# A change to a kernel

A Trainium2 kernel in raw Bass. Each change is traced through the code before it is run; then its result is given, and at the end why.

## The inputs

The reference program's inputs, by name, type and shape:

~~~text
x: float32 [16, 128, 256]
fside_S2_0: float32 [128]
ctx_2048: float32 [16, 128, 256]
L0_attn_W_Q: float32 [16, 256, 128]
L0_attn_b_Q: float32 [16, 128]
L0_attn_W_K: float32 [16, 256, 128]
L0_attn_b_K: float32 [16, 128]
L0_attn_W_V: float32 [16, 256, 128]
L0_attn_b_V: float32 [16, 128]
L0_attn_W_O: float32 [16, 128, 256]
L0_attn_b_O: float32 [256]
L0_xattn_k: float32 [16, 256]
L0_ffn_gate_w: float32 [16, 256]
L0_ffn_expert_gate_up: float32 [16, 352, 256]
L0_ffn_expert_down: float32 [16, 256, 176]
L0_ffn_shared_gate_up: float32 [1408, 256]
L0_ffn_shared_down: float32 [256, 704]
L0_ffn_shared_gate_vec: float32 [1, 256]
~~~

## The kernel

This version passes the check below. Parts that the changes do not touch are left out, as marked.

~~~python
import numpy as np
import concourse.bass as bass
from concourse import mybir
from contextlib import ExitStack
F32 = mybir.dt.float32
F32R = mybir.dt.float32r
ALU = mybir.AluOpType
ACT = mybir.ActivationFunctionType
AX = mybir.AxisListType
BATCH, SEQ, D = 16, 128, 256
HEADS, DH = 16, 128
PAIRS = HEADS // 2
GB = 4
GROUPS = BATCH // GB
GT = GB * SEQ
CH = D // 128
PW = 6 * 128
QE, QO, KE, KO, VV = 0, 128, 256, 384, 512
# ... lines 19 to 21 left out
WRING = 3
W_AT = [p % WRING for p in range(PAIRS)]
# ... lines 24 to 26 left out
RANKS = 8
FILTERS = SEQ // RANKS
EXPERTS, TOPK, INTER, SHARED = 16, 4, 176, 704
# ... lines 30 to 36 left out
FILL = 7 * 4 * 128
# ... lines 38 to 52 left out
def decoder(nc, x_in, wqkv_in, bqk_in, bv_in, wo_in, bo_in, trig_in, mask_in, ident_in,
            ctx_in, ctxt_in, skip_in, toep_in, same_in, gate_in, gue_in, gus_in, down_in, downs_in,
            count_in, route_in, out):
    rows_dram = nc.dram_tensor("xs", (ROWS, XW), F32, kind="Internal").ap()
    sums_dram = [nc.dram_tensor(f"sums{i}", (TOKENS + 128, D), F32, kind="Internal").ap() for i in range(YBUFS)]
    w_dram = nc.dram_tensor("w_dram", (PAIRS, 2, 128, CH, PW), F32, kind="Internal").ap()
    with ExitStack() as ctx:
        def sb(name, shape, dt=F32, c=ctx):
            return c.enter_context(nc.sbuf_tensor(name, shape, dt))
# ... lines 62 to 65 left out
        banks = [bank(f"bank{i}") for i in range(8)]
# ... lines 67 to 110 left out
        before = sb("before", [128, EXPERTS])
# ... lines 112 to 114 left out
        tctx = ExitStack()
        w_hi = sb("w_hi", [128, WRING, CH, PW], F32R, tctx)
        w_lo = sb("w_lo", [128, WRING, CH, PW], F32R, tctx)
        xt_hi = sb("xt_hi", [128, CH, GT], F32R, tctx)
        xt_lo = sb("xt_lo", [128, CH, GT], F32R, tctx)
        xhat = sb("xhat", [128, GB, D], c=tctx)
        trig = sb("trig", [128, 2, GB, SEQ], c=tctx)
# ... lines 122 to 128 stand in the diff
        z_t = [sb(f"z_t{h}", [128, GB, SEQ], c=tctx) for h in range(2)]
        wo = sb("wo", [128, HEADS, D], c=tctx)
        bqk = sb("bqk", [128, PAIRS, 4], c=tctx)
        bv = sb("bv", [128, HEADS], c=tctx)
        bo = sb("bo", [128, D], c=tctx)
        mask = sb("mask", [128, SEQ], c=tctx)
        negmax = sb("negmax", [128, 2, GB], c=tctx)
        total = sb("total", [128, 2, GB], c=tctx)
        rtotal = sb("rtotal", [128, 2, GB], c=tctx)
        zeros = sb("zeros", [128, 4, XW], c=tctx)
        tctx.close()
        proj = banks[0:2]
        score = banks[2:4]
        pt_bank, zt_bank = banks[4], banks[5]
        qk_bank = [proj[0], proj[1], pt_bank, proj[0]]
        v_bank = [proj[1], pt_bank]
# ... lines 145 to 150 left out
        v_t = sb("v_t", [128, CH * GB, SEQ], c=xctx)
        kctx = ExitStack()
        th_early = sb("th_early", [128, CH, GT], F32R, kctx)
        tl_early = sb("tl_early", [128, CH, GT], F32R, kctx)
# ... lines 155 to 204 left out
        wo_loaded = sem("wo_loaded")
# ... lines 206 to 219 left out
        qk_used = sem("qk_used")
        rot_dve = sem("rot_dve")
        rot_pool = sem("rot_pool")
        v_ready = sem("v_ready")
        v_taken = sem("v_taken")
        s_ready = sem("s_ready")
        s_taken = sem("s_taken")
# ... lines 227 to 230 left out
        pt_ready = sem("pt_ready")
        pt_taken = sem("pt_taken")
        zt_ready = sem("zt_ready")
# ... lines 234 to 238 left out
        conv_loaded = sem("conv_loaded")
# ... lines 240 to 270 left out
        tl_done = sem("tl_done")
# ... lines 272 to 310 left out
        y_stored = [sem(f"y_stored{i}") for i in range(YBUFS)]
        diag_ready, spread, spread_taken, matched, id_ready = [sem(n) for n in ("diag_ready", "spread", "spread_taken", "matched", "id_ready")]
# ... lines 313 to 318 stand in the diff
                    step(g, p, lambda k, g=g, p=p: g > 0 or p >= k, g == 0)
            for p in range(3):
                step(GROUPS, p, lambda k, p=p: p < k, False)
        @block.sync
        def _(sp):
            sp.dma_start(x[:, 0:GB, :], x_in[:, 0:GB, :]).then_inc(x_in_sem[0], 16)
            sp.dma_start(ident[:], ident_in).then_inc(ident_loaded, 16)
            def keep(p):
                sp.wait_ge(w_hi_done, 2 * p + 2)
                sp.wait_ge(w_lo_done, 2 * p + 2)
                sp.dma_start(w_dram[p, 0], w_hi[:, W_AT[p]].bitcast(F32)).then_inc(w_stored[W_AT[p]], 16)
                sp.dma_start(w_dram[p, 1], w_lo[:, W_AT[p]].bitcast(F32)).then_inc(w_stored[W_AT[p]], 16)
            def fill(n):
                rows = rows_dram[n * FILL:(n + 1) * FILL, :].rearrange("(n p r) d -> p n r d", p=128, r=4)
                sp.dma_start(rows, zeros[:].unsqueeze(1).to_broadcast([128, FILL // 512, 4, XW])).then_inc(zero_filled, 16)
            n = 0
            for p in range(PAIRS):
# ... lines 336 to 341 left out
                if p == 0:
                    sp.dma_start(bqk[:], bqk_in).then_inc(small_loaded, 16)
                    sp.dma_start(trig[:], trig_in).then_inc(small_loaded, 16)
# ... lines 345 to 355 stand in the diff
                    sp.dma_start(ctxg[:], ctx_in[:, 0:GB, :]).then_inc(ctx_loaded, 16)
                    sp.dma_start(c_t[:], ctxt_in[0]).then_inc(ctxt_loaded, 16)
# ... lines 358 to 366 left out
            keep(PAIRS - 1)
            for g in range(1, GROUPS):
                for p in range(PAIRS):
                    at = W_AT[p]
                    if g == 1 and W_NTH[p] == 0:
                        sp.wait_ge(w_stored[at], 32 * W_USES[at])
                    sp.wait_ge(v_ready, 2 * (PAIRS * (g - 1) + W_BEFORE[p] + 1))
# ... lines 374 to 376 left out
                    sp.dma_start(w_hi[:, at].bitcast(F32), w_dram[p, 0]).then_inc(w_loaded[at], 16)
                    sp.dma_start(w_lo[:, at].bitcast(F32), w_dram[p, 1]).then_inc(w_loaded[at], 16)
                    if g == 1:
                        fill(p + 4)
                    if g == 2 and p < YBUFS:
                        rows = sums_dram[p].rearrange("(n p) d -> p n d", p=128)
                        sp.dma_start(rows, zeros[:, 0, 0:D].unsqueeze(1).to_broadcast([128, TOKENS // 128 + 1, D])).then_inc(sums_zero, 16)
# ... lines 384 to 386 left out
            sp.wait_ge(v_ready, 2 * PAIRS * GROUPS)
# ... lines 388 to 414 left out
            for j in range(BATCH // 2):
                for i in range(YBUFS):
                    rows = sums_dram[i][j * 256:(j + 1) * 256, :]
                    sp.dma_start(ys[j][:, i], rows.rearrange("(b p) d -> p b d", b=2)).then_inc(ys_loaded[j], 16)
# ... lines 419 to 426 left out
        def _(pe):
# ... lines 428 to 430 left out
            def product3(o, parts):
                n = len(parts)
                for i, (lh, ll, rh, rl) in enumerate(parts):
                    nc.tensor.matmul(o, lh, rh, start=(i == 0), stop=False)
                    nc.tensor.matmul(o, lh, rl, start=False, stop=False)
                    last = nc.tensor.matmul(o, ll, rh, start=False, stop=(i == n - 1))
                return last
            def token_turn(n):
                g, routed = TURNS[n]
                if routed:
                    pe.wait_ge(xh_ready, GB * (g + 1))
                else:
                    pe.wait_ge(xs_ready, GB * (g + 1))
                for c in range(CH):
                    for b in range(GB):
                        src = xh[:, b, c * 128:(c + 1) * 128] if routed else again[:, b, c * 128:(c + 1) * 128]
                        last = nc.tensor.transpose(banks[c][:, b * 128:(b + 1) * 128], src, ident[:])
                    last.then_inc(tt_ready, 1)
            def token_logits(g, o):
                n = TURN_OF[True][g]
                hi, lo = th[TURN_AT[n]], tl[TURN_AT[n]]
                pe.wait_ge(tl_done, CH * (n + 1))
                if g == 0:
                    pe.wait_ge(gate_lo_done, 1)
                for b in range(GB):
                    t = slice(b * 128, (b + 1) * 128)
# ... lines 457 to 480 left out
                return last
# ... lines 482 to 491 stand in the diff
                    last = nc.tensor.transpose(pt_bank[:, b * 128:(b + 1) * 128],
                                               prob[h][:, b, :], ident[:])
                last.then_inc(pt_ready, 1)
            def weigh_values(s, p, h, first):
                pe.wait_ge(pt_taken, s * 2 - 4 + h + 1)
                if not (first and p == 2 and h == 0):
                    pe.wait_ge(zt_taken, s * 2 - 4 + h)
                if h == 0 and p == 3 and 2 * PAIRS <= s < GROUPS * PAIRS:
                    pe.wait_ge(logit_taken, s // PAIRS - 1)
                if h == 0 and p == 4 and 2 * PAIRS <= s < GROUPS * PAIRS:
                    pe.wait_ge(rank_taken, s // PAIRS - 1)
                for b in range(GB):
                    last = nc.tensor.matmul(zt_bank[:, b * 128:(b + 1) * 128],
                                            v[p % 2][:, b, h * DH:(h + 1) * DH],
                                            prob_t[h][:, b, :], start=True, stop=True)
                last.then_inc(zt_ready, 1)
            def cross_turn_v(h):
                pe.wait_ge(xn_ready, GB * (h + 1))
                for c in range(CH):
                    for b in range(GB):
                        last = nc.tensor.transpose(banks[c][:, b * 128:(b + 1) * 128],
                                                   xn[:, b, c * 128:(c + 1) * 128], ident[:])
                    last.then_inc(vt_ready, 1)
# ... lines 515 to 519 left out
            def cross_conv(h, f, o):
                pe.wait_ge(kv_ready, FILTERS * h + f + 1)
                n = GB * RANKS * RANKS
                k = kv[f % 4][:].rearrange("p n j i -> p (n j i)")
                nc.tensor.matmul(o[:, 0:n], toep[:, f, 0:128], k[:, 0:n], start=True, stop=True)
                nc.tensor.matmul(o[:, n:2 * n], toep[:, f, 128:256], k[:, 0:n], start=True, stop=False)
                nc.tensor.matmul(o[:, n:2 * n], toep[:, f, 0:128], k[:, n:2 * n],
                                 start=False, stop=True).then_inc(y_ready, 1)
            def cross_back(h):
                pe.wait_ge(o_ready, FILTERS * (h + 1))
                for j in range(2):
                    for b in range(2):
                        for c in range(CH):
# ... lines 533 to 563 stand in the diff
                    return
                pe.wait_ge(pt_taken, s * 2 - 2)
# ... lines 566 to 569 left out
                else:
                    f = 4 * (p - 4)
                    cross_conv(h, f + 2, pt_bank)
                    pe.wait_ge(y_taken, FILTERS * h + f + 2)
                    cross_conv(h, f + 3, banks[1])
            def beside_free(g, p, i):
# ... lines 576 to 578 left out
                if h > 0 and p == 2 and i < 2:
                    pe.wait_ge(tl_done, CH * (h - 1) + i + 1)
                if h >= 0 and p == 3:
                    if i == 0:
                        pe.wait_ge(vt_taken, 2 * h + 1)
                    elif i < 3:
                        pe.wait_ge(skip_taken, 2 * h + i)
                if h >= 0 and p >= 4 and i < 3:
# ... lines 587 to 603 stand in the diff
                        if not first and c == 0:
                            pe.wait_ge(qk_used, s * 4)
                        if not first and c == 1:
                            pe.wait_ge(v_taken, s * 2 - 1)
# ... lines 608 to 611 left out
                if live(3):
                    r = (p - 3) % PAIRS
                    pe.wait_ge(zt_taken, s * 2 - 4)
                    if r == 0:
                        if first:
                            pe.wait_ge(wo_loaded, 16)
                        else:
                            pe.wait_ge(acc_taken, g * 2)
                    for b in range(GB):
                        for h in range(2):
                            last = nc.tensor.matmul(
                                acc[b // 2][:, (b % 2) * D:(b % 2 + 1) * D], z_t[h][:, b, :],
# ... lines 624 to 652 stand in the diff
                    if live(0):
                        beside_free(g, p, i)
                        if first and i == 0:
                            pe.wait_ge(w_hi_done, 2 * p + 2)
                            pe.wait_ge(w_lo_done, 2 * p + 2)
                        if not first and i == 0:
                            at = W_AT[p]
                            pe.wait_ge(w_loaded[at], 32 * ((g - 1) * W_USES[at] + W_NTH[p] + 1))
                        if i == 0 and p == 0:
                            pe.wait_ge(xt_hi_done, g * 2 + 2)
                            pe.wait_ge(xt_lo_done, g * 2 + 2)
# ... lines 664 to 670 stand in the diff
                            pe.wait_ge(v_taken, s * 2)
                        elif i == 3:
                            pe.wait_ge(qk_used, s * 4 + 1)
# ... lines 674 to 677 left out
                if p == 1 and g == GROUPS:
                    pe.wait_ge(back_added, 2 * (GROUPS - 1))
                    token_turn(2)
            attention(step)
            def shared_block(blk, o, q):
                f = slice(blk * 128, (blk + 1) * 128)
                return product3_at(o[:], [(gus_hi[:, c, f], gus_lo[:, c, f], th[q][:, c, :], tl[q][:, c, :])
                                       for c in range(CH)])
            def shared_up(k, i):
                n, q = k * SCH + i, SHARED_AT[k]
                if n == 0:
                    pe.wait_ge(gus_lo_done, 1)
                    pe.wait_ge(s_taken, 2 * PAIRS * GROUPS)
                    pe.wait_ge(zt_taken, 2 * PAIRS * GROUPS)
                if i == 0:
                    pe.wait_ge(tl_done, CH * ((2, 3, 5, 4)[k] + 1))
# ... lines 694 to 848 left out
        def _(act):
            def split_hi(n):
                act.wait_ge(raw_loaded[n % 2], 16 * (n // 2 + 1))
                p = n // CH
                if p >= WRING and n % CH == 0:
                    act.wait_ge(w_stored[W_AT[p]], 32 * W_NTH[p])
                    act.wait_ge(v_ready, 2 * (p - WRING) + 2)
                nc.scalar.copy(w_hi[:, W_AT[p], n % CH, :], raw[n % 2][:]).then_inc(w_hi_done, 1)
# ... lines 857 to 866 left out
            def take_turned(dst, h, ready, taken):
                for c in range(CH):
                    act.wait_ge(ready, 2 * h + c + 1)
                    nc.scalar.copy(dst[:, c * GB:(c + 1) * GB, :],
                                   banks[c][:].rearrange("p (b t) -> p b t", b=GB)).then_inc(taken, 1)
            def tokens_high(n):
                for c in range(CH):
# ... lines 874 to 881 left out
                    nc.scalar.copy(th[TURN_AT[n]][:, c, :], banks[c][:]).then_inc(th_done, 1)
            def beside_first(g, p, live):
                if g == 1 and p == 1:
                    act.wait_ge(consts_loaded, 3 * 16)
                    nc.scalar.copy(gate_hi[:], gate[:]).then_inc(gate_hi_done, 1)
                if g > 1 and live(0) and p == 2:
                    tokens_high(g - 2)
# ... lines 889 to 891 left out
            def step(g, p, live, first):
                s = g * PAIRS + p
                def exps(h):
                    act.wait_ge(max_ready, s * 2 - 2 + h + 1)
                    for b in range(GB):
                        last = nc.scalar.activation(prob[h][:, b, :], prob[h][:, b, :], ACT.Exp,
# ... lines 898 to 910 stand in the diff
                        nc.scalar.copy(xt_hi[:, c, :], proj[c][:]).then_inc(xt_hi_done, 1)
                if p == 1 and 1 < g < GROUPS:
                    root((g - 2) * GB, (g - 1) * GB)
                if first and p < PAIRS - 1:
                    split_hi(2 * p + 2)
                    split_hi(2 * p + 3)
                beside_first(g, p, live)
                if p == 1 and g == GROUPS:
                    root((g - 2) * GB, (g - 1) * GB)
                if live(2):
                    for i in range(4):
                        h = i % 2
                        if i < 2:
                            act.wait_ge(pt_ready, s * 2 - 4 + h + 1)
                            if live(3):
                                act.wait_ge(zt_ready, s * 2 - 6 + h + 1)
                            nc.scalar.copy(prob_t[h][:], pt_bank[:].rearrange("p (b n) -> p b n", b=GB)).then_inc(pt_taken, 1)
                        else:
                            act.wait_ge(zt_ready, s * 2 - 4 + h + 1)
# ... lines 930 to 933 left out
                            n = 2 * ((p - 2) % PAIRS) + h
                            nc.scalar.activation(z_t[h][:], zt_bank[:].rearrange("p (b n) -> p b n", b=GB),
# ... lines 936 to 941 stand in the diff
                    exps(0)
# ... lines 943 to 948 left out
            def expert_high(lo, hi):
                for e in range(lo, hi):
# ... lines 951 to 953 left out
                    nc.scalar.copy(gue_hi[:, e], gue_raw[:, e]).then_inc(gue_hi_done, 1)
# ... lines 955 to 965 left out
            nc.scalar.copy(gus_hi[:], gus_raw[:]).then_inc(gus_hi_done, 1)
# ... lines 967 to 995 left out
            def slot_high(s):
# ... lines 997 to 999 left out
                nc.scalar.copy(xe_hi[s % 2][:], banks[s % 2][:, 0:D].rearrange("p (c t) -> p c t", c=CH)).then_inc(eh_hi_done, 1)
# ... lines 1001 to 1005 left out
            def slot_turned_take(s):
# ... lines 1007 to 1009 left out
                nc.scalar.copy(eht[s % 2][:], banks[4 + s % 2][:, 0:256].rearrange("p (c t) -> p c t", c=2)).then_inc(eht_taken, 1)
# ... lines 1011 to 1022 left out
        def _(pool):
            nc.gpsimd.memset(zeros[:], 0.0).then_inc(zero_ready, 1)
            def core_step(g, p, live, first):
                s = g * PAIRS + p
                for m in range(2):
                    if live(0):
                        pool.wait_ge(qk_used, s * 4 + 2 * m + 2)
                        if live(1):
                            pool.wait_ge(s_ready, s * 2)
                        pool_rot(m, s)
                    if m == 0 and live(1):
                        pool.wait_ge(rtotal_ready, s * 2 - 1)
                        nc.gpsimd.tensor_tensor(prob[0][:], prob[0][:],
                                                rtotal[:, 0, :].unsqueeze(2).to_broadcast([128, GB, SEQ]),
                                                ALU.mult).then_inc(prob_ready[0], 1)
                        pool.wait_ge(prob_ready[0], s)
                if p == 5 and live(0):
                    pool.wait_ge(small_loaded, SMALL)
                    pool.wait_ge(xhat_ready, g * GB + GB)
                    xg = x[:, g * GB:(g + 1) * GB, :]
                    nc.gpsimd.tensor_tensor(xg, xg, bo[:].unsqueeze(1).to_broadcast([128, GB, D]),
# ... lines 1044 to 1055 stand in the diff
                    at = g * GB * TOPK + n
                    nc.gpsimd.indirect_dma_start(
# ... lines 1058 to 1060 left out
            def cross_skip(h):
                for j in range(2):
                    pool.wait_ge(skip_taken, 2 * h + j + 1)
                    xs = x[:, h * GB + 2 * j:h * GB + 2 * j + 2, :]
                    nc.gpsimd.tensor_tensor(xs, xs, vcs[:, 2 * j:2 * j + 2, :], ALU.add).then_inc(skip_added, 1)
            def cross_kv(h, f):
                u = FILTERS * h + f
                ch = slice(f * RANKS, (f + 1) * RANKS)
                wide = [128, CH * GB, RANKS, RANKS]
# ... lines 1070 to 1076 left out
                nc.gpsimd.tensor_tensor(kv[f % 4][:], c_t[:, :, ch].unsqueeze(3).to_broadcast(wide),
                                        v_t[:, :, ch].unsqueeze(2).to_broadcast(wide), ALU.mult).then_inc(kv_ready, 1)
            def step(g, p, live, first):
                core_step(g, p, live, first)
                if g > 0 and live(0) and 2 <= p < PAIRS - 2:
# ... lines 1082 to 1103 left out
            for s in range(SLOTS):
# ... lines 1105 to 1108 left out
                nc.gpsimd.indirect_dma_start(
                    sums_dram[s % YBUFS], bass.IndirectOffsetOnAxis(ap=token_at[:, s:s + 1], axis=0), ysb[s % YBUFS][:], None,
                    compute_op=ALU.add).then_inc(y_stored[s % YBUFS], 16)
        @block.vector
        def _(dve):
# ... lines 1114 to 1118 left out
            def token_moments(lo, hi):
# ... lines 1120 to 1133 left out
                nc.vector.tensor_scalar(v, mv[:, lo:hi, 1], EPS, None, ALU.add).then_inc(var_ready, 1)
                dve.wait_ge(var_ready, 2 * k + 1)
                nc.vector.reciprocal(n, v).then_inc(var_ready, 1)
            def token_roots(lo, hi):
# ... lines 1138 to 1144 left out
                nc.vector.tensor_scalar(n, n, -0.5, 1.5, ALU.mult, ALU.add).then_inc(newton_done, 1)
# ... lines 1146 to 1148 left out
            def normalise(dst, b, done):
                nc.vector.tensor_scalar(dst, x[:, b, :], mv[:, b, 0:1], rstd[:, b:b + 1],
                                        ALU.subtract, ALU.mult).then_inc(done, 1)
            token_stats(0, GB)
            def split_lo(n):
                dve.wait_ge(w_hi_done, n + 1)
                at = W_AT[n // CH]
                nc.vector.tensor_tensor(w_lo[:, at, n % CH, :], raw[n % 2][:],
                                        w_hi[:, at, n % CH, :].bitcast(F32), ALU.subtract).then_inc(w_lo_done, 1)
            def step(g, p, live, first):
                s = g * PAIRS + p
                if first and p == 0:
                    split_lo(0)
                    split_lo(1)
                if p == 0 and live(0):
                    for c in range(CH):
                        dve.wait_ge(xt_hi_done, g * 2 + c + 1)
                        nc.vector.tensor_tensor(xt_lo[:, c, :], proj[c][:], xt_hi[:, c, :].bitcast(F32),
                                                ALU.subtract).then_inc(xt_lo_done, 1)
                    if first:
                        dve.wait_ge(small_loaded, SMALL)
                if first and p == 6:
                    token_roots(GB, BATCH)
                if p == (1 if g else PAIRS - 1) and g < GROUPS - 1:
                    dve.wait_ge(xt_ready, g * 2 + 2)
# ... lines 1174 to 1182 stand in the diff
                        nc.vector.scalar_tensor_tensor(
                            prob[h][:], score[h][:].rearrange("p (b t) -> p b t", b=GB), SCALE,
                            mask[:].unsqueeze(1).to_broadcast([128, GB, SEQ]), ALU.mult, ALU.add).then_inc(s_taken, 1)
                        dve.wait_ge(s_taken, s * 2 - 2 + h + 1)
                        nc.vector.tensor_reduce(negmax[:, h, :], prob[h][:], AX.X, ALU.max, negate=True).then_inc(max_ready, 1)
# ... lines 1188 to 1191 left out
                for m in range(2):
                    t = turn[m]
                    if live(0):
# ... lines 1195 to 1202 stand in the diff
                                trig[:].rearrange("p a b t -> p a (b t)"), ALU.add, ALU.mult)
                            last.then_inc(qk_used, 1)
                    if live(1):
                        totals(m)
                for m in range(2):
                    t = turn[m]
                    if live(0):
# ... lines 1210 to 1225 stand in the diff
                if p == 2 and g > 0 and live(0):
                    cross_head(g - 1)
                if first and p == 4:
# ... lines 1229 to 1242 left out
            def cross_skip(h, j, o):
                dve.wait_ge(skip_summed, 2 * h + j + 1)
                b = slice(2 * j, 2 * j + 2)
                nc.vector.tensor_tensor(vcs[:, b, :], o[:].rearrange("p (b n) -> p b n", b=2),
                                        ctxg[:, b, :], ALU.mult).then_inc(skip_taken, 1)
            def cross_mult(h, f, o):
                u = FILTERS * h + f
                wide = [128, CH * GB, RANKS, RANKS]
                ch = slice(f * RANKS, (f + 1) * RANKS)
                dve.wait_ge(y_ready, u + 1)
                if u >= 2:
                    dve.wait_ge(o_ready, u - 1)
                nc.vector.tensor_tensor(zc[f % 2][:], o[:].rearrange("p (n j i) -> p n j i", j=RANKS, i=RANKS),
                                        c_t[:, :, ch].unsqueeze(2).to_broadcast(wide), ALU.mult).then_inc(y_taken, 1)
            def cross_sum(h, f):
                u = FILTERS * h + f
                dve.wait_ge(y_taken, u + 1)
                if f == 0 and h:
                    dve.wait_ge(back_ready, 2 * h)
                nc.vector.tensor_reduce(o_t[:, :, f * RANKS:(f + 1) * RANKS], zc[f % 2][:], AX.X, ALU.add).then_inc(o_ready, 1)
            def cross_add(h):
                dve.wait_ge(skip_added, 2 * (h + 1))
                for j in range(2):
                    dve.wait_ge(back_ready, 2 * h + j + 1)
                    xs = x[:, h * GB + 2 * j:h * GB + 2 * j + 2, :]
                    nc.vector.tensor_tensor(xs, banks[j][:].rearrange("p (b n) -> p b n", b=2), xs,
                                            ALU.add).then_inc(back_added, 1)
            def tokens_low(n):
                at = TURN_AT[n]
                for c in range(CH):
                    dve.wait_ge(th_done, CH * n + c + 1)
                    nc.vector.tensor_tensor(tl[at][:, c, :], banks[c][:], th[at][:, c, :].bitcast(F32),
                                            ALU.subtract).then_inc(tl_done, 1)
# ... lines 1276 to 1329 left out
            def route_place(g, bank):
                dve.wait_ge(rank_ready, g + 1)
                nc.vector.tensor_tensor(pos[:], bank[:, 0:GB * EXPERTS].rearrange("p (b e) -> p b e", b=GB),
                                        ebase.unsqueeze(1).to_broadcast([128, GB, EXPERTS]), ALU.add).then_inc(rank_taken, 1)
# ... lines 1334 to 1342 left out
            def slot_table():
                wide = [128, EXPERTS, EXPERTS]
# ... lines 1345 to 1358 left out
                nc.vector.tensor_scalar(slot[:, 1:2], slot[:, 1:2], slot_row, None, ALU.add).then_inc(slot_ready, 1)
# ... lines 1360 to 1377 left out
            def shared_add(k):
                dve.wait_ge(hm_used, SCH * (k + 1))
                for b in range(GB):
                    t = SHARED_OF[k] * GB + b
                    nc.vector.scalar_tensor_tensor(x[:, t, :], banks[6 + b // 2][:, (b % 2) * D:(b % 2 + 1) * D],
                                                   share[:, t:t + 1], x[:, t, :], ALU.mult, ALU.add).then_inc(acc_added, 1)
# ... lines 1384 to 1394 left out
            def expert_low(e):
                dve.wait_ge(gue_hi_done, e + 1)
                nc.vector.tensor_tensor(gue_lo[:, e], gue_raw[:, e], gue_hi[:, e].bitcast(F32), ALU.subtract).then_inc(gue_lo_done, 1)
            def beside(g, p, live):
                h = g - 1
                if g == 1 and p == 1:
                    dve.wait_ge(gate_hi_done, 1)
                    nc.vector.tensor_tensor(gate_lo[:], gate[:], gate_hi[:].bitcast(F32), ALU.subtract).then_inc(gate_lo_done, 1)
# ... lines 1403 to 1417 left out
                if g == GROUPS and p == 1:
                    token_moments(2 * GB, 3 * GB)
                    tokens_normal(2)
# ... lines 1421 to 1428 stand in the diff
                        dve.wait_ge(bo_added, g)
                        xs = x[:, h * GB + 2 * i:h * GB + 2 * i + 2, :]
                        nc.vector.tensor_tensor(xs, acc[i][:].rearrange("p (b n) -> p b n", b=2), xs,
                                                ALU.add).then_inc(acc_taken, 1)
# ... lines 1433 to 1435 left out
                    dve.wait_ge(acc_taken, 2 * g)
                    token_moments(h * GB, (h + 1) * GB)
# ... lines 1438 to 1448 stand in the diff
                    cross_skip(h, 0, banks[1])
# ... lines 1450 to 1455 stand in the diff
                    cross_sum(h, f + 3)
# ... lines 1457 to 1459 left out
            def conv(lo, hi):
                for f in range(lo, hi):
                    cross_mult(GROUPS - 1, f, banks[f % 2])
                    cross_sum(GROUPS - 1, f)
# ... lines 1464 to 1523 left out
            def slot_low(s):
# ... lines 1525 to 1527 left out
                nc.vector.tensor_tensor(xe_lo[s % 2][:], banks[s % 2][:, 0:D].rearrange("p (c t) -> p c t", c=CH),
                                        xe_hi[s % 2][:].bitcast(F32), ALU.subtract).then_inc(eh_lo_done, 1)
# ... lines 1530 to 1647 left out
~~~

## The check

Each version is built for the chip and then run in the instruction-level simulator with its race detector on. The run must end, and the outputs must be finite and agree with the reference within bounds. A version can fail by a data race, a semaphore race, a deadlock, NaN or inf, wrong values, a read of memory that it has not written, or a refusal by the build. The simulator fills memory that was never written with NaN and refuses most reads of bytes that still belong to an earlier tile.

## Change 1, to the kernel above

~~~diff
--- before.py
+++ after.py
@@ -122,7 +122,7 @@
         raw = [sb(f"raw{i}", [128, PW], c=tctx) for i in range(2)]
         turn_all = [sb(f"turn{m}", [128, 4, GT], c=tctx) for m in range(2)]
         turn = [[t[:, i, :] for i in range(4)] for t in turn_all]
-        rot = [[sb(f"rot{m}{h}", [128, GT], c=tctx) for h in range(2)] for m in range(2)]
+        rot = [[sb(f"rot{m}{i}", [128, GT], c=tctx) for i in range(2)] for m in range(2)]
         v = [sb(f"v{i}", [128, GB, 2 * DH], c=tctx) for i in range(2)]
         prob = [sb(f"prob{h}", [128, GB, SEQ], c=tctx) for h in range(2)]
         prob_t = [sb(f"prob_t{h}", [128, GB, SEQ], c=tctx) for h in range(2)]
@@ -313,6 +313,9 @@
         ys_loaded = [sem(f"ys_loaded{j}") for j in range(BATCH // 2)]
         sums_zero = sem("sums_zero")
         block = ctx.enter_context(nc.Block())
+        def value_order(g, p, live):
+            late = live(1) and live(2) and (p in (1, 2) or (g == 0 and p > 2))
+            return (1, 0) if late else (0, 1)
         def attention(step):
             for g in range(GROUPS):
                 for p in range(PAIRS):
@@ -345,11 +348,13 @@
                     sp.dma_start(mask[:], mask_in).then_inc(small_loaded, 16)
                     sp.dma_start(bv[:], bv_in).then_inc(small_loaded, 16)
                     sp.dma_start(bo[:], bo_in.partition_broadcast(128)).then_inc(small_loaded, 16)
+                if p == 1:
+                    sp.dma_start(wo[:], wo_in).then_inc(wo_loaded, 16)
+                if p == 2:
                     for g in range(1, GROUPS):
                         sp.dma_start(x[:, g * GB:(g + 1) * GB, :],
                                      x_in[:, g * GB:(g + 1) * GB, :]).then_inc(x_in_sem[g], 16)
-                    sp.dma_start(wo[:], wo_in).then_inc(wo_loaded, 16)
-                if p == 1:
+                if p == 3:
                     sp.dma_start(skip[:], skip_in).then_inc(skip_loaded, 16)
                     sp.dma_start(same[:], same_in).then_inc(skip_loaded, 16)
                     sp.dma_start(toep[:], toep_in).then_inc(conv_loaded, 16)
@@ -482,10 +487,10 @@
             def project(p, col, o):
                 return product3(o, [(w_hi[:, W_AT[p], c, col:col + 128], w_lo[:, W_AT[p], c, col:col + 128],
                                      xt_hi[:, c, :], xt_lo[:, c, :]) for c in range(CH)])
-            def transpose_probs(s, h, live):
+            def transpose_probs(s, h, live, order):
                 pe.wait_ge(prob_ready[h], s - 1)
                 if h == 0 and live(1):
-                    pe.wait_ge(v_taken, s * 2)
+                    pe.wait_ge(v_taken, s * 2 - 1 + order.index(1))
                 else:
                     pe.wait_ge(pt_taken, s * 2 - 4 + h)
                 for b in range(GB):
@@ -533,31 +538,42 @@
                             last = nc.tensor.transpose(banks[j][:, (2 * b + c) * 128:(2 * b + c + 1) * 128],
                                                        o_t[:, c * GB + 2 * j + b, :], ident[:])
                     last.then_inc(back_ready, 1)
-            def beside_first(g, p, live):
-                s, h = g * PAIRS + p, g - 1
-                wide = (g > 0 and (p == 3 or p >= 4) and live(0)) or (p == 0 and h > 0) or (p == 2 and h > 0 and live(0))
-                if not wide:
-                    return
+            def two_banks_free(g, p, live):
+                s = g * PAIRS + p
                 if p == 0 and live(0):
                     pe.wait_ge(xt_hi_done, g * 2 + 2)
                     pe.wait_ge(xt_lo_done, g * 2 + 2)
                 else:
                     pe.wait_ge(qk_used, s * 4)
+            def beside_first(g, p, live):
+                s, h = g * PAIRS + p, g - 1
+                if g == 0 or not live(0) or p in (0, 1, 3) or (p == 2 and h == 0):
+                    return
+                two_banks_free(g, p, live)
+                if p == 2:
+                    token_turn(h - 1)
+                    return
                 pe.wait_ge(v_taken, s * 2 - 1)
-                if p == 0:
-                    cross_back(h - 1)
-                elif p == 2:
-                    token_turn(h - 1)
-                elif p == 3:
-                    cross_turn_v(h)
-                else:
-                    if p == 4:
-                        pe.wait_ge(conv_loaded, 16)
-                    if p == 4 and h > 0:
+                if p == 4:
+                    pe.wait_ge(conv_loaded, 16)
+                    if h > 0:
                         pe.wait_ge(zt_taken, s * 2 - 4)
                         token_ranks(h - 1, zt_bank)
-                    for i in range(2):
-                        cross_conv(h, 4 * (p - 4) + i, banks[i])
+                cross_conv(h, 4 * (p - 4), banks[0])
+            def between_weighings(g, p, live):
+                s, h = g * PAIRS + p, g - 1
+                if p == 0 and h > 0:
+                    two_banks_free(g, p, live)
+                    pe.wait_ge(v_taken, s * 2 - 1)
+                    cross_back(h - 1)
+                if g == 0 or not live(0):
+                    return
+                if p == 3:
+                    two_banks_free(g, p, live)
+                    pe.wait_ge(v_taken, s * 2 - 1)
+                    cross_turn_v(h)
+                if p >= 4:
+                    cross_conv(h, 4 * (p - 4) + 1, banks[1])
             def beside_second(g, p, live):
                 s, h = g * PAIRS + p, g - 1
                 if not live(0) or g == 0 or p < 3:
@@ -587,17 +603,23 @@
                     pe.wait_ge(y_taken, FILTERS * h + 4 * (p - 4) + (1, 4, 3)[i])
             def step(g, p, live, first):
                 s = g * PAIRS + p
+                order = value_order(g, p, live)
+                def project_values(half):
+                    q = (p - 1) % PAIRS
+                    if half == 0 and p == 2 and g > 1 and live(0):
+                        pe.wait_ge(tl_done, CH * (g - 1))
+                    pe.wait_ge(qk_used, s * 4 - 2 + half)
+                    for b in range(2):
+                        t = (2 * half + b) * SEQ
+                        last = product3(v_bank[half][:, b * 256:(b + 1) * 256],
+                                        [(xt_hi[:, c, t:t + SEQ], xt_lo[:, c, t:t + SEQ],
+                                          w_hi[:, W_AT[q], c, VV:VV + 256], w_lo[:, W_AT[q], c, VV:VV + 256])
+                                         for c in range(CH)])
+                    last.then_inc(v_ready, 1)
                 if live(1):
-                    q = (p - 1) % PAIRS
-                    for half in range(2):
-                        pe.wait_ge(qk_used, s * 4 - 2 + half)
-                        for b in range(2):
-                            t = (2 * half + b) * SEQ
-                            last = product3(v_bank[half][:, b * 256:(b + 1) * 256],
-                                            [(xt_hi[:, c, t:t + SEQ], xt_lo[:, c, t:t + SEQ],
-                                              w_hi[:, W_AT[q], c, VV:VV + 256], w_lo[:, W_AT[q], c, VV:VV + 256])
-                                             for c in range(CH)])
-                        last.then_inc(v_ready, 1)
+                    project_values(order[0])
+                    if order == (0, 1):
+                        project_values(1)
                 if p == 0 and live(0):
                     pe.wait_ge(xhat_ready, g * GB + GB)
                     for c in range(CH):
@@ -624,29 +646,29 @@
                                 wo[:, 2 * r + h, :], start=(r == 0 and b % 2 == 0 and h == 0),
                                 stop=(r == PAIRS - 1 and h == 1), skip_group_check=True)
                     last.then_inc(wo_done, 1)
-                if g == 0 or p not in (0, 3):
-                    beside_first(g, p, live)
-                for h in range(2):
+                beside_first(g, p, live)
+                if live(2):
+                    transpose_probs(s, 0, live, order)
+                if live(1):
+                    pe.wait_ge(rot_dve, s * 2)
+                    pe.wait_ge(rot_pool, s * 2)
                     if live(2):
-                        transpose_probs(s, h, live)
-                        if h == 1:
-                            weigh_values(s, p, 0, first)
-                        if h == 1 and p == 3 and g > 0:
-                            beside_first(g, p, live)
-                    if live(1):
-                        if h == 0:
-                            pe.wait_ge(rot_dve, s * 4)
-                            pe.wait_ge(rot_pool, s * 4)
-                        if live(2):
-                            pe.wait_ge(s_taken, s * 2 - 4 + h + 1)
-                        for b in range(GB):
-                            t = slice(b * SEQ, (b + 1) * SEQ)
-                            last = nc.tensor.matmul(score[h][:, t], rot[0][h][:, t], rot[1][h][:, t],
-                                                    start=True, stop=True)
-                        last.then_inc(s_ready, 1)
-                        if h == 0 and p == 0 and g > 0:
-                            beside_first(g, p, live)
+                        pe.wait_ge(s_taken, s * 2 - 2)
+                    for b in range(GB):
+                        t = slice(b * SEQ, (b + 1) * SEQ)
+                        for i in range(2):
+                            for h in range(2):
+                                rows = slice(64 * h, 64 * h + 64)
+                                last = nc.tensor.matmul(score[h][:, t], rot[0][i][rows, t], rot[1][i][rows, t],
+                                                        start=(i == 0), stop=(i == 1))
+                                if b == GB - 1 and i == 1:
+                                    last.then_inc(s_ready, 1)
                 if live(2):
+                    transpose_probs(s, 1, live, order)
+                    weigh_values(s, p, 0, first)
+                    between_weighings(g, p, live)
+                    if live(1) and order == (1, 0):
+                        project_values(0)
                     weigh_values(s, p, 1, first)
                 beside_second(g, p, live)
                 for i, col in enumerate((QE, QO, KE, KO)):
@@ -664,7 +686,7 @@
                         elif i == 0:
                             pe.wait_ge(qk_used, s * 4)
                         elif i == 1 and p > 0:
-                            pe.wait_ge(v_taken, s * 2 - 1)
+                            pe.wait_ge(v_taken, s * 2 - 1 + order.index(0))
                         elif i == 2 and live(2):
                             pe.wait_ge(pt_taken, s * 2 - 2)
                         elif i == 2 and live(1):
@@ -898,13 +920,17 @@
                                                     bias=negmax[:, h, b:b + 1],
                                                     accum_out=total[:, h, b:b + 1])
                     last.then_inc(exp_done, 1)
-                for half in range(2):
-                    if live(1):
-                        act.wait_ge(v_ready, s * 2 - 2 + half + 1)
-                        if live(3):
-                            act.wait_ge(zt_ready, s * 2 - 4)
-                        nc.scalar.copy(v[(p - 1) % 2][:, 2 * half:2 * half + 2, :],
-                                       v_bank[half][:].rearrange("p (b n) -> p b n", b=2)).then_inc(v_taken, 1)
+                order = value_order(g, p, live)
+                def take_values(half):
+                    act.wait_ge(v_ready, s * 2 - 1 + order.index(half))
+                    if live(3):
+                        act.wait_ge(zt_ready, s * 2 - 4)
+                    nc.scalar.copy(v[(p - 1) % 2][:, 2 * half:2 * half + 2, :],
+                                   v_bank[half][:].rearrange("p (b n) -> p b n", b=2)).then_inc(v_taken, 1)
+                if live(1):
+                    take_values(order[0])
+                    if order == (0, 1):
+                        take_values(1)
                 if p == 0 and live(0):
                     for c in range(CH):
                         act.wait_ge(xt_ready, g * 2 + c + 1)
@@ -936,6 +962,8 @@
                                                  ACT.Identity, bias=bv[:, n:n + 1]).then_inc(zt_taken, 1)
                         if i == 2 and p == 3 and g > 0 and live(0):
                             take_turned(v_t, g - 1, vt_ready, vt_taken)
+                        if i == 2 and live(1) and order == (1, 0):
+                            take_values(0)
                 if first and p == 5:
                     root(GB, BATCH)
                 if live(1):
@@ -1044,12 +1072,8 @@
                                             ALU.add).then_inc(bo_added, 1)
                     pool.wait_ge(bo_added, g + 1)
             def pool_rot(m, s):
-                nc.gpsimd.tensor_tensor(rot[m][0][0:64, :], turn[m][0][0:64, :], turn[m][3][0:64, :],
-                                        ALU.subtract).then_inc(rot_pool, 1)
-                pool.wait_ge(rot_pool, s * 4 + 2 * m + 1)
-                nc.gpsimd.tensor_tensor(rot[m][1][64:128, :], turn[m][1][64:128, :], turn[m][2][64:128, :],
-                                        ALU.add).then_inc(rot_pool, 1)
-                pool.wait_ge(rot_pool, s * 4 + 2 * m + 2)
+                nc.gpsimd.tensor_tensor(rot[m][1][:], turn[m][1], turn[m][2], ALU.add).then_inc(rot_pool, 1)
+                pool.wait_ge(rot_pool, s * 2 + m + 1)
             def scatter(g, lo, hi):
                 pool.wait_ge(dest_ready, g + 1)
                 for n in range(lo, hi):
@@ -1174,9 +1198,6 @@
                     for b in range(GB):
                         normalise(xhat[:, b, :], (g + 1) * GB + b, xhat_ready)
                 beside(g, p, live)
-                if first and p < PAIRS - 1:
-                    split_lo(2 * p + 2)
-                    split_lo(2 * p + 3)
                 if live(1):
                     for h in range(2):
                         dve.wait_ge(s_ready, s * 2 - 2 + h + 1)
@@ -1195,8 +1216,8 @@
                         for i in range(2):
                             dve.wait_ge(qk_ready, s * 4 + 2 * m + i + 1)
                             if i == 0 and live(1):
-                                dve.wait_ge(rot_pool, s * 4 - 2 + 2 * m)
-                                dve.wait_ge(rot_dve, s * 4 - 2 + 2 * m)
+                                dve.wait_ge(rot_pool, s * 2 - 1 + m)
+                                dve.wait_ge(rot_dve, s * 2 - 1 + m)
                             last = nc.vector.scalar_tensor_tensor(
                                 turn_all[m][:, 2 * i:2 * i + 2, :], qk_bank[2 * m + i][:].unsqueeze(1).to_broadcast([128, 2, GT]),
                                 bqk[:, p, 2 * m + i:2 * m + i + 1],
@@ -1210,16 +1231,15 @@
                         dve.wait_ge(qk_used, s * 4 + 2 * m + 2)
                         if live(1):
                             dve.wait_ge(s_ready, s * 2)
-                        nc.vector.tensor_tensor(rot[m][1][0:64, :], t[0][64:128, :], t[3][64:128, :],
-                                                ALU.subtract).then_inc(rot_dve, 1)
-                    if live(0):
-                        nc.vector.tensor_tensor(rot[m][0][64:128, :], t[1][0:64, :], t[2][0:64, :],
-                                                ALU.add).then_inc(rot_dve, 1)
+                        nc.vector.tensor_tensor(rot[m][0][:], t[0], t[3], ALU.subtract).then_inc(rot_dve, 1)
                 if live(1):
                     dve.wait_ge(rtotal_ready, s * 2)
                     nc.vector.tensor_tensor(prob[1][:], prob[1][:],
                                             rtotal[:, 1, :].unsqueeze(2).to_broadcast([128, GB, SEQ]),
                                             ALU.mult).then_inc(prob_ready[1], 1)
+                if first and p < PAIRS - 1:
+                    split_lo(2 * p + 2)
+                    split_lo(2 * p + 3)
                 if p == 0 and g > 1 and live(0):
                     dve.wait_ge(back_added, 2 * (g - 1))
                     token_moments((g - 2) * GB, (g - 1) * GB)
@@ -1421,8 +1441,6 @@
                     dve.wait_ge(gus_hi_done, 1)
                     nc.vector.tensor_tensor(gus_lo[:], gus_raw[:], gus_hi[:].bitcast(F32), ALU.subtract).then_inc(gus_lo_done, 1)
                     tokens_low(2)
-                if p == 0 and h > 0:
-                    cross_add(h - 1)
                 if p == 2 and h >= 0:
                     for i in range(2):
                         dve.wait_ge(wo_done, g * PAIRS)
@@ -1438,11 +1456,11 @@
                 if p >= 4:
                     f = 4 * (p - 4)
                     cross_mult(h, f, banks[0])
-                    cross_mult(h, f + 1, banks[1])
                     cross_sum(h, f)
-                    cross_sum(h, f + 1)
             def beside_scored(g, p, live):
                 h = g - 1
+                if p == 0 and h > 0:
+                    cross_add(h - 1)
                 if h < 0 or not live(0):
                     return
                 if p == 3:
@@ -1450,6 +1468,8 @@
                     cross_skip(h, 1, pt_bank)
                 if p >= 4:
                     f = 4 * (p - 4)
+                    cross_mult(h, f + 1, banks[1])
+                    cross_sum(h, f + 1)
                     cross_mult(h, f + 2, pt_bank)
                     cross_mult(h, f + 3, banks[1])
                     cross_sum(h, f + 2)
~~~

### Trace

1. The diff, hunk by hunk.
 - `rot`: same four buffers, names keyed by `i`.
 - `value_order`: returns (1,0) or (0,1) per step.
 - sync: `wo` moves to p==1, the x loads to p==2, skip/same/toep/ctx loads to p==3.
 - `transpose_probs`: `v_taken` threshold uses `order.index(1)`.
 - PE: `beside_first` splits into `two_banks_free`, `beside_first`, `between_weighings`, on banks 0 and 1.
 - PE `step`: `project_values(half)`; both score heads now issue between `transpose_probs` 0 and 1, as K=64 matmuls.
 - Projection column i==1: `v_taken` threshold.
 - ACT: `take_values(half)`, half 0 possibly after i==2.
 - Pool and DVE: one full-height rotation each per m; `rot_pool` and `rot_dve` count 2 per step.
 - DVE: `split_lo` moves to the end of the step; `cross_add` and the mult/sum of f+1 move to `beside_scored`.

2. Rotation values. `turn` 0, 1 are the even bank times trig 0, 1; `turn` 2, 3 the odd bank times trig 0, 1. New `rot[m][0] = t0 - t3` and `rot[m][1] = t1 + t2` on 128 rows, with head h in rows 64h to 64h+63. The score sums i=0 and i=1 over those 64 rows, which are the old 128 terms per head. Every DVE operand now starts at partition 0. Rows 0-63 write only `score[0]` and rows 64-127 only `score[1]`; the Trainium skill's PSUM page forbids different row tiles in one bank at once, and here each row tile has its own bank. Each b opens with start at i==0 and closes at i==1 before the next b, so no open group loses its bits.

3. Rotation counts. After pair s-1 both semaphores hold 2s. PE waits `rot_dve, s * 2`; at s=1 that is 2, both m of pair 0. DVE before rewriting `turn_all[m]` waits `s * 2 - 1 + m`: at s=5, 9 and 10, which are pair 4's m=0 and m=1. Pool's own wait `s * 2 + m + 1` matches. Both writers wait `s_ready, s * 2` before overwriting `rot`. These close.

4. Value order. For g=0, p=2, s=2 the order is (1,0). `project_values(1)` waits `qk_used` 7, index 2 of pair 1, whose bank is `pt_bank`. ACT takes it at `v_ready` 3, giving `v_taken` 3; `transpose_probs(0)` waits 4-1+0 = 3. Half 0 goes to `proj[1]` after weighing 0; ACT waits `v_ready` 4 after i==2, giving `v_taken` 4; column i==1 waits 3+1 = 4. At s=11 (p=3, g=1) the order is (0,1), and the thresholds return to 22 and 21. At g=4, p=0 the order is (0,1); at p=1 live(1) is false. Does half 0 collide with `token_turn` in bank 1 at p==2? At g=2 it waits `tl_done` 2, both reads of turn 0. Closed.

5. Could ACT and PE block each other there? ACT i==2 needs `zt_ready` from weighing 0, then `v_ready` from half 0, which PE issues next without needing ACT's later work. Weighing 1 needs `zt_taken`, which ACT raises before `take_values(0)`. No cycle.

6. Banks 0 and 1 elsewhere. At p>=4, `beside_first` waits `qk_used, s * 4` and `v_taken, s * 2 - 1` before bank 0; the conv f+1 into bank 1 comes later on the same queue. DVE takes f, then f+1, f+2, f+3, the order of PE's `y_ready`. At p==0 `cross_back` waits xt_lo_done or qk_used, and v_taken; `cross_add` after the scores waits `back_ready`. PE's scores no longer depend on it. The column waits after `cross_back` are partly left out.

7. `split_lo` at the step's end. PE step p needs `w_lo_done` 2p+2, raised by DVE step p-1. ACT's split for pair p+1 precedes step p's exps and needs raw from splits of pair p, done at the end of DVE step p-1. No cycle appears. The moved loads: `wo_loaded` is first waited at s=3 and `conv_loaded` at g=1; both are reachable. The first wait on `x_in_sem[1]` is left out.

8. The reordering of scores and `transpose_probs(1)` removes an order: who protects `prob[1]`? PE's reader at step s is `nc.tensor.transpose(pt_bank[...], prob[h][:, b, :], ident[:])`. DVE's writer in the same step is `scalar_tensor_tensor(prob[h][:], score[h]...)` for pair s-1. Around it stand, consecutively in the numbering, `if live(1):`, `for h in range(2):`, `dve.wait_ge(s_ready, s * 2 - 2 + h + 1)` at line 1182, then the write at 1183. No left-out line lies between, and no `pt_ready` wait is there.

9. Before the change, PE issued transpose 0, score 0, transpose 1, score 1. Matmuls complete in program order, as the Trainium skill's TensorE page states, so `s_ready` 2s implied that `prob[1]` had been read. Now, at s=2: transpose 0, all 16 score matmuls raising `s_ready` to 3 and 4, then transpose 1. DVE's h=0 pass needs 3; its h=1 pass needs 4; both are met before transpose 1 even starts.

10. Does another wait close it? Between the two, DVE waits only on its own `s_taken`. The reduce sits on DVE too. Transpose 1 itself waits `prob_ready[1]` >= 1, met in the previous step, and `pt_taken` >= 1, from ACT's copy of `pt_bank`. That delays the reader and holds no DVE write. `pt_ready` 2 reaches ACT only; ACT's `max_ready` wait concerns exps afterwards. In g=0 at p=2 the printed `beside` work (p==2 needs h>=0) is inactive. `prob[0]` remains covered, since transpose 0 precedes the scores.

11. Forecast: the riskiest access is DVE's write of `prob[1]` at s=2 against PE's transpose read of pair 0's probabilities. Nothing orders them on any schedule, and the same pair of accesses recurs in later steps. If DVE wins, the values are wrong as well, but the unordered access is what the race detector meets first. The other counts close on the printed lines.

Verdict before the run: it fails with a data race (chance of passing: 4 in 100).

### Result

The version failed with a data race.

~~~text
RaceCondition: Single-core race (core 0)
READ(prob1) without proper synchronization with prior op WRITE(prob1) which is DVE instruction #48, but this READ is only synchronized with DVE instructions through #45.
Prior Instruction I-13841 : DVE TensorScalarPtr wait:S[s_ready]>=4 out=[dt.float32@prob1_set:[[512, 128], [1, 512]]] in=[dt.float32@bank3_set:[[512, 128], [1, 512]], 0.08838834764831845, dt.float32@mask_set:[[128, 128], [0, 4], [1, 128]]] op0=AluOpType.mult reverse0=False op1=AluOpType.add reverse1=False apply_transpose=False is_tensor_scalar_addr=False is_scalar_tensor_tensor=True is_tensor_tensor_scan=False negate_second_output=False  update:S[s_taken]++1
Current Instruction I-1737 :  PE Matmult wait:S[pt_taken]>=1 out=[dt.float32@bank4_set:[[512, 128], [1, 128]]] in=[dt.float32@ident_set:[[128, 128], [1, 128]], dt.float32@prob1_set:[[512, 128], [1, 128]]] start_tensor_calc=True stop_tensor_calc=True is_transpose=True tile_size=(128, 128) tile_position=(0, 0) 
~~~

## Trying a fix

Steps 8 to 10 found this fault. In the message, DVE instruction #48, waiting `s_ready` >= 4, writes `prob1`; PE's transpose, waiting `pt_taken` >= 1, is covered only through #45. A repair must hold DVE's h=1 write until transpose 1 raises `pt_ready` to `s * 2 - 2`.

~~~diff
--- before.py
+++ after.py
@@ -1202,4 +1202,6 @@
                     for h in range(2):
                         dve.wait_ge(s_ready, s * 2 - 2 + h + 1)
+                        if h == 1 and live(2):
+                            dve.wait_ge(pt_ready, s * 2 - 2)
                         nc.vector.scalar_tensor_tensor(
                             prob[h][:], score[h][:].rearrange("p (b t) -> p b t", b=GB), SCALE,
~~~

`pt_ready` rises twice per step from step 2, so transpose 1 of step s brings it to 2s-2, the count that ACT already uses. That transpose needs only earlier DVE work and ACT's copy for h=0, which stands before `exps`, so no cycle shows on the printed lines. The new order of scores and transposes stays. The remaining risk is a second fault in left-out lines, such as the first wait on `x_in_sem[1]` or a bank handover after `cross_back`. Chance of passing: 85 in 100.

The patched version passed the check.

The pass confirms the added wait under the simulator and its race detector; the patched version was not run on a chip. It cures the fault: `prob[1]` is rewritten only after transpose 1. It gives up the overlap of DVE's h=1 masking with that transpose and with the ACT copy it waits for. Issuing transpose 1 ahead of the scores on PE would restore the old cover by `s_ready`, so "A repair must hold" above is too strong: the added wait is one repair, not the only one.

## Why change 1 failed

The rule comes from the code and the message: a semaphore protects a read only if it is raised after that read. In the passing kernel, transpose 1 stood before head 1's scores on PE. Matmuls complete in program order by the Trainium skill's TensorE page, so that score's `s_ready` implied that the read was done.

A chip could be harmed too (not run): the Trainium skill's architecture page says engines run in parallel and synchronize only through semaphores, so PE could transpose new scores in place of probabilities.

The trace in hindsight. The forecast was right. Steps 8 to 10 decided it: `s_ready` lost its cover of transpose 1, and no other DVE wait replaced it.

Step 9 is false in "both are met before transpose 1 even starts": the code gives no such order, since `s_ready` 4 shows only that the score matmuls completed, and by the TensorE page a next matmul may overlap an earlier one's drain. The write and the read were simply unordered.

Steps 6 and 7 rested partly on left-out lines and said so. The patched version keeps the value order, the counts and the moved loads, which settles those doubts for the simulator check alone.

To carry over. When PE instructions are reordered, check for each semaphore which earlier reads its increment used to imply; here moving the scores ahead of a transpose let DVE overwrite that transpose's input buffer.
